# A change to a kernel

A Trainium2 kernel in raw Bass. Each change is traced through the code before it is run; then its result is given, and at the end why.

## The kernel

This version passes the check below. Parts that the changes do not touch are left out, as marked.

~~~python
import concourse.bass as bass
from concourse import mybir
from contextlib import ExitStack
F32 = mybir.dt.float32
F16 = mybir.dt.float16
BF16 = mybir.dt.bfloat16
I32 = mybir.dt.int32
ACT = mybir.ActivationFunctionType
ALU = mybir.AluOpType
AXX = mybir.AxisListType.X
P = 128
LOGP = 7
N = 6250
D = 256
E = 100000
KD = D // P
NB = 50
NP = NB * P
FULL = N // P
TAIL = N - FULL * P
# ... lines 21 to 28 stand in the diff
NEG_SLOPE = 0.2
class Chain:
    def __init__(self, eng, sem):
        self.eng, self.sem, self.base, self.n = eng, sem, 0, 0
    def at(self, base):
        self.base, self.n = base, 0
    def mark(self, ins):
        ins.then_inc(self.sem, 1)
        self.n += 1
    def wait(self):
        self.eng.wait_ge(self.sem, self.base + self.n)
    def __call__(self, ins):
        self.mark(ins)
        self.wait()
class Phase:
    def __init__(self, nc, name):
        self.nc, self.name, self.ctx, self.sems = nc, name, ExitStack(), []
    def __enter__(self):
        self.ctx.__enter__()
        return self
    def __exit__(self, *a):
        if self.sems and a[0] is None:
            with self.nc.Block() as block:
                @block.sync
                def _(sp):
                    for s in self.sems:
                        sp.sem_clear(s)
        return self.ctx.__exit__(*a)
    def sb(self, name, shape, dt=F32):
        return self.ctx.enter_context(self.nc.sbuf_tensor(f"{self.name}_{name}", shape, dt))
    def ps(self, name, shape=(P, 512), dt=F32):
        return self.ctx.enter_context(self.nc.psum_tensor(f"{self.name}_{name}", list(shape), dt))
    def sem(self, name):
        self.sems.append(self.ctx.enter_context(self.nc.semaphore(f"{self.name}_{name}")))
        return self.sems[-1]
    def indirect(self, k, count):
        before = k.indirect_before
        k.indirect_before += 16 * count
        return k.indirect, before
    def gathers(self, k, rounds):
        before = k.hops_before
        k.hops_before += 16 * U * rounds
        return k.hops, before
    def block(self):
        return self.nc.Block()
def constants(nc, k):
    with Phase(nc, "const") as ph:
        made = ph.sem("made")
        with ph.block() as block:
            @block.gpsimd
            def _(pool):
                c = Chain(pool, made)
                c(nc.gpsimd.iota(k.cols[:], [[1, P]], base=0, channel_multiplier=0, allow_small_or_imprecise_dtypes=True))
                c(nc.gpsimd.iota(k.part[:], [[0, 1]], base=0, channel_multiplier=1, allow_small_or_imprecise_dtypes=True))
                c(nc.gpsimd.memset(k.ident[:], 0.0))
                c(nc.gpsimd.affine_select(out=k.ident[:], in_=k.ident[:], compare_op=ALU.not_equal, fill=1.0,
                                          base=0, pattern=[[-1, P]], channel_multiplier=1))
                c(nc.gpsimd.memset(k.ones[:], 1.0))
                c(nc.gpsimd.memset(k.onesf[:], 1.0))
                c(nc.gpsimd.memset(k.before[:], 1.0))
                c(nc.gpsimd.affine_select(out=k.before[:], in_=k.before[:], compare_op=ALU.is_gt, fill=0.0,
                                          base=0, pattern=[[1, P]], channel_multiplier=-1))
def load_rows(nc, x, X):
    with Phase(nc, "load") as ph:
        zeroed, loaded = ph.sem("zeroed"), ph.sem("loaded")
        with ph.block() as block:
            @block.vector
            def _(dve):
                nc.vector.memset(X[:, FULL:NB, :], 0.0).then_inc(zeroed, 1)
            @block.sync
            def _(sp):
                sp.dma_start(X[:, 0:FULL, :], x[0:FULL * P, :].rearrange("(b p) d -> p b d", p=P)).then_inc(loaded, 16)
                sp.wait_ge(zeroed, 1)
                sp.dma_start(X[0:TAIL, FULL, :], x[FULL * P:N, :]).then_inc(loaded, 16)
                sp.wait_ge(loaded, 32)
def store_rows(nc, X, out):
    with Phase(nc, "store") as ph:
        stored = ph.sem("stored")
        with ph.block() as block:
            @block.sync
# ... lines 109 to 150 left out
def sort_items(nc, k, name, bins, prep, C, G, NBIN, TM, TROW, HU, RW, records, pos_out=None, tile_bin=None, prefill=None,
               staged=None, beside=(None, None, None)):
    NG = C // G
    with Phase(nc, name) as ph:
# ... lines 155 to 209 left out
        with ph.block() as block:
# ... lines 211 to 225 left out
            def _(dve):
# ... lines 227 to 239 left out
                while s < NBIN:
                    ch.mark(nc.vector.tensor_copy(incl[:, 1 - cur, 0:s], incl[:, cur, 0:s]))
                    ch(nc.vector.tensor_tensor(incl[:, 1 - cur, s:NBIN], incl[:, cur, s:NBIN], incl[:, cur, 0:NBIN - s], ALU.add))
# ... lines 243 to 260 left out
        with ph.block() as block:
# ... lines 262 to 266 left out
            def _(dve):
# ... lines 268 to 271 left out
                with dve.Fori(0, NG // 2) as i:
                    for j in range(2):
# ... lines 274 to 280 left out
                        ch.mark(nc.vector.tensor_tensor(run[:, 1 - j], run[:, j], tot_ps[j][:, 0:NBIN], ALU.add))
                        ch(nc.vector.tensor_tensor(ranks[:], rank_ps[j][:, 0:G * NBIN].rearrange("p (g b) -> p g b", g=G),
                                                   run[:, j].unsqueeze(1).broadcast_to([P, G, NBIN]), ALU.add))
# ... lines 284 to 294 left out
                ch2(nc.vector.scalar_tensor_tensor(low[:], low[:], float(TROW), high[:], ALU.mult, ALU.add))
# ... lines 296 to 322 left out
        sent, before = ph.indirect(k, C // 2)
# ... lines 324 to 376 left out
class EdgeOrder:
# ... lines 378 to 382 left out
    def plan(self, k, beside=(None, None, None)):
        G = 8
        with Phase(self.nc, f"{self.name}b") as ph:
# ... lines 386 to 388 left out
            self.tb_dram = sort_items(self.nc, k, self.name, bins, EdgePrep(self.nc, self.key, self.other, self.weight),
                                      EC, G, NB, ET, EROW, 8, 4, self.records, prefill=prefill,
                                      staged=(self.places, self.recs), beside=beside)
    def load(self, SRT, tile_block, zero_tail=None):
        nc = self.nc
        with Phase(nc, f"{self.name}l") as ph:
            loaded, zeroed = ph.sem("loaded"), ph.sem("zeroed")
            with ph.block() as block:
                @block.vector
                def _(dve):
                    nc.vector.memset(tile_block[0:1, ET:EROW], 0).then_inc(zeroed, 1)
                    if zero_tail is not None:
                        nc.vector.memset(zero_tail[:, ET:EROW, :], 0.0).then_inc(zeroed, 1)
                @block.sync
                def _(sp):
                    sp.dma_start(SRT[:], self.records.rearrange("(p t) r -> p t r", p=P)).then_inc(loaded, 16)
                    sp.dma_start(tile_block[0:1, 0:ET], self.tb_dram[0:ET].unsqueeze(0)).then_inc(loaded, 16)
# ... lines 406 to 418 left out
        self.before = k.scattered_before
# ... lines 420 to 458 left out
def propagate(nc, k, hop, table, SRT, tile_block, agg):
    with Phase(nc, f"prop{hop}") as ph:
# ... lines 461 to 468 left out
        QUADS = ET // (NS * U)
        assert ET % (NS * U) == 0
        got, before = ph.gathers(k, QUADS)
        with ph.block() as block:
            @block.scalar
            def _(act):
# ... lines 475 to 489 left out
                prep(ET // U, 0)
# ... lines 491 to 514 left out
            def _(dve):
# ... lines 516 to 523 left out
                with dve.Fori(0, QUADS) as i:
                    for r in range(NS):
                        n = NS * i + r
                        blocks = blocks_of(nc, mybir.EngineType.DVE, tile_block, n)
                        for u in range(U):
# ... lines 529 to 532 left out
                            nc.vector.tensor_tensor(agg[:, bass.ds(b, 1), :], agg[:, bass.ds(b, 1), :],
                                                    ps[u][:, 0:D].unsqueeze(1), ALU.add).then_inc(added, 1)
def load_broadcast(nc, sp, dst, src, sem):
    sp.dma_start(dst, src.unsqueeze(0).broadcast_to([P, src.shape[0]])).then_inc(sem, 16)
def gat_tables(nc, k, X, W_src, W_dst, att_src, att_dst, table, atable, QT, beside):
    W8 = D + 2 * HEADS
    with Phase(nc, "gt") as ph:
# ... lines 540 to 558 left out
        with ph.block() as block:
# ... lines 560 to 575 left out
            def _(dve):
# ... lines 577 to 606 left out
                nc.vector.tensor_tensor(As[:], A[:, :, 0:HEADS], sh, ALU.add).then_inc(shifted, 1)
# ... lines 608 to 649 left out
def gat_max(nc, k, atable, SRT, tile_block, AE, QT):
    with Phase(nc, "gm") as ph:
# ... lines 652 to 666 left out
        QUADS = ET // (NS * U)
        assert ET % (NS * U) == 0 and NS * UA % ND == 0
        got, before = ph.gathers(k, QUADS)
        with ph.block() as block:
# ... lines 671 to 677 left out
                    act.wait_ge(got[r], before + i * (16 * U) + 16 * U)
                    for u in range(UA):
                        act.wait_ge(mm, n * U + u + 2 * U - (3 if u >= ND else 4))
                        for h in range(HEADS):
                            nc.scalar.activation(diag[:, (r * UA + u) % ND, h], k.ident[:], ACT.Copy,
                                                 scale=AG[:, r, u, h:h + 1]).then_inc(diags, 1)
                for r in range(NS):
                    index(r, r, None)
                with act.Fori(0, QUADS) as i:
                    for r in range(NS):
                        n = NS * i + r
                        diagonals(n, r, i)
                        act.wait_ge(last_made, n + 1)
                        index(n + NS, r, i)
            @block.gpsimd
            def _(pool):
                with pool.Fori(0, QUADS) as i:
                    for r in range(NS):
                        n = NS * i + r
                        pool.wait_ge(indexed, n + 1)
                        pool.sem_inc(turns)
                        for u in range(U):
                            nc.gpsimd.indirect_dma_start(
                                out=AG[:, r, u, :], out_offset=None, in_=atable[:, :],
                                in_offset=bass.IndirectOffsetOnAxis(ap=idx[:, r, u:u + 1], axis=0)).then_inc(got[r], 16)
            @block.tensor
            def _(pe):
                pe.sem_inc(mm, 2 * U)
                with pe.Fori(0, QUADS) as i:
                    for r in range(NS):
                        n = NS * i + r
                        pe.wait_ge(built, n + 1)
                        for u in range(U):
                            if u < UA:
                                pe.wait_ge(diags, (n * UA + u + 1) * HEADS)
                            else:
                                pe.wait_ge(last_made, n + 1)
                            pe.wait_ge(topped, n * U + u + 1)
                            entries = diag[:, (r * UA + u) % ND] if u < UA else last_diag[:, r % 2]
                            nc.tensor.matmul(ps[u][:, 0:HEADS * P], S[:, r % 2, u, :],
                                             entries.rearrange("p h e -> p (h e)"), start=True, stop=True).then_inc(mm, 1)
            @block.vector
            def _(dve):
                dve.sem_inc(topped, U)
                nc.vector.memset(MX[:], 0.0).then_inc(zeroed, 1)
                dve.wait_ge(zeroed, 1)
                def build(n, r):
                    nc.vector.tensor_tensor(
                        S[:, r % 2], k.cols[:].unsqueeze(1).broadcast_to([P, U, P]),
                        SRT[:, bass.ds(n * U, U), 1].unsqueeze(2).broadcast_to([P, U, P]), ALU.is_equal).then_inc(built, 1)
                def largest(n, u):
                    dve.wait_ge(mm, 2 * U + n * U + u + 1)
                    nc.vector.tensor_reduce(top[:, u], ps[u][:, 0:HEADS * P].rearrange("p (h e) -> p h e", h=HEADS),
                                            AXX, ALU.max).then_inc(topped, 1)
                def enter(n, r, u, b):
                    dve.wait_ge(topped, U + n * U + u + 1)
                    if not (r == 0 and u == 0):
                        dve.wait_ge(maxed, n * U + u)
                    nc.vector.tensor_tensor(MX[:, bass.ds(b, 1), :], MX[:, bass.ds(b, 1), :],
                                            top[:, u].unsqueeze(1), ALU.max).then_inc(maxed, 1)
                build(0, 0)
                with dve.Fori(0, QUADS) as i:
                    for r in range(NS):
                        n = NS * i + r
                        if r % 2 == 0:
                            blocks = blocks_of(nc, mybir.EngineType.DVE, tile_block, n, 2)
                        b = blocks[r % 2 * U:r % 2 * U + U]
                        dve.wait_ge(got[r], before + i * (16 * U) + 16 * U)
                        nc.vector.tensor_tensor(last_diag[:, r % 2], k.ident[:].unsqueeze(1).broadcast_to([P, HEADS, P]),
                                                AG[:, r, UA, :].unsqueeze(2).broadcast_to([P, HEADS, P]), ALU.mult).then_inc(last_made, 1)
                        nc.vector.tensor_copy(AE[:, bass.ds(n * U, U), :], AG[:, r]).then_inc(kept, 1)
                        for u in range(U):
                            largest(n, u)
                            if u:
                                enter(n, r, u - 1, b[u - 1])
                            if u == 2:
                                build(n + 1, r + 1)
                        enter(n, r, U - 1, b[U - 1])
                dve.wait_ge(maxed, ET)
                ch = Chain(dve, step)
# ... lines 758 to 764 stand in the diff
        G = room[:].rearrange("p b d -> p (b d)")[:, 0:NS * U * D].rearrange("p (s u d) -> p s u d", s=NS, u=U)
        idx = ph.sb("idx", [P, NS, U], I32)
        S = ph.sb("S", [P, NS, U, P])
        ST = ph.sb("ST", [P, U, P], BF16)
        Q3 = ph.sb("Q3", [P, NB, 3, 2 * HEADS], BF16)
        rest = ph.sb("rest", [P, NB, 2 * HEADS])
        q = ph.sb("q", [P, U, 2 * HEADS])
        e1 = ph.sb("e1", [P, U, HEADS])
        e2 = ph.sb("e2", [P, U, HEADS])
        e3 = ph.sb("e3", [P, U, HEADS])
        M = ph.sb("M", [P, 2, U, HEADS, HW])
        NO = 4
        NT = 4
        Q = 3 * 2 * HEADS
        psT = [ph.ps(f"T{j}") for j in range(2)]
        psQ = [ph.ps(f"Q{j}") for j in range(2)]
        psO = [ph.ps(f"O{j}") for j in range(NO)]
        indexed, built, mm, added = ph.sem("indexed"), ph.sem("built"), ph.sem("mm"), ph.sem("added")
        zeroed, turns, trans, tcopied = ph.sem("zeroed"), ph.sem("turns"), ph.sem("trans"), ph.sem("tcopied")
# ... lines 784 to 790 stand in the diff
            @block.scalar
            def _(act):
                def index(n, r):
                    nc.scalar.copy(idx[:, r], SRT[:, bass.ds(n * U, U), 0]).then_inc(indexed, 1)
                def take_turned(n):
                    for j, (a, z) in enumerate(((0, NT), (NT, U))):
                        act.wait_ge(trans, 2 * n + j + 1)
                        nc.scalar.copy(ST[:, a:z], psT[j][:, 0:(z - a) * P].rearrange("p (u e) -> p u e", e=P)).then_inc(tcopied, 1)
                def weigh(n, hf):
                    act.wait_ge(logits, n + 1)
                    nc.scalar.activation(M[:, hf, :, :, HD], e3[:], ACT.Exp).then_inc(weighed, 1)
                for r in range(NS):
                    index(r, r)
                take_turned(0)
                weigh(0, 0)
                take_turned(1)
                with act.Fori(0, QUADS) as i:
                    for r in range(NS):
                        n, hf = NS * i + r, r % 2
                        act.wait_ge(msgs, NPART * (n + 1))
                        index(n + NS, r)
                        take_turned(n + 2)
                        weigh(n + 1, 1 - hf)
            @block.gpsimd
            def _(pool):
                with pool.Fori(0, QUADS) as i:
                    for r in range(NS):
                        n = NS * i + r
                        pool.wait_ge(indexed, n + 1)
                        pool.sem_inc(turns)
                        for u in range(U):
                            nc.gpsimd.indirect_dma_start(
                                out=G[:, r, u, :], out_offset=None, in_=table[:, :],
                                in_offset=bass.IndirectOffsetOnAxis(ap=idx[:, r, u:u + 1], axis=0)).then_inc(got[r], 16)
            @block.tensor
            def _(pe):
                def turn(n, r):
                    pe.wait_ge(built, n + 1)
                    for first, last in ((0, NT), (NT, U)):
                        for u in range(first, last):
                            done = nc.tensor.transpose(psT[u // NT][:, (u % NT) * P:(u % NT + 1) * P], S[:, r, u, :], k.ident[:])
                        done.then_inc(trans, 1)
                def ask(n, hf, blocks):
                    for u in range(U):
                        if u in (0, NT):
                            pe.wait_ge(tcopied, 2 * n + 1 + u // NT)
                        last = nc.tensor.matmul(psQ[hf][:, u * Q:(u + 1) * Q], ST[:, u],
                                                Q3[:, bass.ds(blocks[u], 1)].rearrange("p a j q -> p (a j q)"),
                                                start=True, stop=True)
                    last.then_inc(asked, 1)
                def product(n, r, hf, u):
                    pe.wait_ge(msgs, n * NPART + part_of[u] + 1)
                    if u >= NO:
                        pe.wait_ge(added, n * U + u - NO + 1)
                    nc.tensor.matmul(psO[u % NO][:, 0:HEADS * HW], S[:, r, u, :],
                                     M[:, hf, u].rearrange("p h c -> p (h c)"), start=True, stop=True).then_inc(mm, 1)
                turn(0, 0)
                ask(0, 0, blocks_of(nc, mybir.EngineType.PE, tile_block, 0))
                turn(1, 1)
                with pe.Fori(0, QUADS) as i:
                    for r in range(NS):
                        n, hf = NS * i + r, r % 2
                        if hf == 0:
                            blocks = blocks_of(nc, mybir.EngineType.PE, tile_block, n + 1, 2)
                        for u in range(NO):
                            product(n, r, hf, u)
                        ask(n + 1, 1 - hf, blocks[hf * U:hf * U + U])
                        for u in range(NO, U):
                            product(n, r, hf, u)
                        turn(n + 2, (r + 2) % NS)
            @block.vector
            def _(dve):
                ch = Chain(dve, zeroed)
                ch.mark(nc.vector.memset(acc[:], 0.0))
                ch(nc.vector.tensor_copy(Q3[:, :, 0], QT[:]))
                ch(nc.vector.tensor_tensor(rest[:], QT[:], Q3[:, :, 0], ALU.subtract))
                ch(nc.vector.tensor_copy(Q3[:, :, 1], rest[:]))
                ch(nc.vector.tensor_tensor(rest[:], rest[:], Q3[:, :, 1], ALU.subtract))
                ch(nc.vector.tensor_copy(Q3[:, :, 2], rest[:]))
                SPLIT = ch.n
                def build(n, r):
                    nc.vector.tensor_tensor(
                        S[:, r], k.cols[:].unsqueeze(1).broadcast_to([P, U, P]),
                        SRT[:, bass.ds(n * U, U), 1].unsqueeze(2).broadcast_to([P, U, P]), ALU.is_equal).then_inc(built, 1)
                def edge_logits(n, hf):
                    def whole():
                        dve.wait_ge(asked, n + 1)
                        ch.at(4 * n + SPLIT)
                        ch.mark(nc.vector.tensor_reduce(q[:], psQ[hf][:, 0:U * Q].rearrange("p (u j q) -> p u q j", u=U, j=3),
                                                        AXX, ALU.add))
                    def plus():
                        ch.wait()
                        ch.mark(nc.vector.tensor_tensor(e1[:], AE[:, bass.ds(n * U, U), :], q[:, :, 0:HEADS], ALU.add))
                    def leaky():
                        ch.wait()
                        ch.mark(nc.vector.scalar_tensor_tensor(e2[:], e1[:], NEG_SLOPE, e1[:], ALU.mult, ALU.max))
                    def minus():
                        ch.wait()
                        ch.mark(nc.vector.tensor_tensor(e1[:], e2[:], q[:, :, HEADS:2 * HEADS], ALU.subtract))
                    def guard():
                        ch.wait()
                        nc.vector.tensor_scalar_min(e3[:], e1[:], 0.0).then_inc(logits, 1)
                    return whole, plus, leaky, minus, guard
                for n in range(2):
                    build(n, n)
                for step in edge_logits(0, 0):
                    step()
                with dve.Fori(0, QUADS) as i:
                    for r in range(NS):
                        n, hf = NS * i + r, r % 2
                        def message(j):
                            a, z = PARTS[j]
                            nc.vector.tensor_tensor(
                                M[:, hf, a:z, :, 0:HD].rearrange("p u h c -> p (u h) c"),
                                G[:, r, a:z].rearrange("p u (h c) -> p (u h) c", h=HEADS),
                                M[:, hf, a:z, :, HD:HW].rearrange("p u h c -> p (u h) c").broadcast_to([P, (z - a) * HEADS, HD]),
                                ALU.mult).then_inc(msgs, 1)
                        def add(u):
                            b = blocks[hf * U + u]
                            dve.wait_ge(mm, n * U + u + 1)
                            dve.wait_ge(added, n * U + u) if u or r else None
                            a = acc[:, bass.ds(b, 1), :, :].rearrange("p a h c -> p a (h c)")
                            nc.vector.tensor_tensor(a, a, psO[u % NO][:, 0:HEADS * HW].unsqueeze(1), ALU.add).then_inc(added, 1)
                        if hf == 0:
                            blocks = blocks_of(nc, mybir.EngineType.DVE, tile_block, n, 2)
                        dve.wait_ge(weighed, n + 1)
                        dve.wait_ge(got[r], before + i * (16 * U) + 16 * U)
                        whole, plus, leaky, minus, guard = edge_logits(n + 1, 1 - hf)
                        message(0)
                        message(1)
                        add(0)
                        message(2)
                        add(1)
                        add(2)
                        add(3)
                        build(n + 2, (r + 2) % NS)
                        whole()
                        add(4)
                        plus()
                        add(5)
                        leaky()
                        add(6)
                        minus()
                        guard()
def gat_finish(nc, k, x, X, acc, bias, gamma, beta, prelu, beside):
    with Phase(nc, "gf") as ph:
        vec = ph.sb("vec", [P, 4, D])
        den = ph.sb("den", [P, NB, HEADS])
        XL = ph.sb("XL", [P, NB, D])
        loaded, step, made = ph.sem("loaded"), ph.sem("step"), ph.sem("made")
        returned = ph.sem("returned")
        norm = RowNorm(nc, ph, XL)
        row = lambda j: vec[:, j].unsqueeze(1).broadcast_to([P, NB, D])
        with ph.block() as block:
            @block.sync
            def _(sp):
                for j, v in enumerate((bias, gamma, beta, prelu)):
                    load_broadcast(nc, sp, vec[:, j, :], v, loaded)
                sp.dma_start(X[:, 0:LENT, :], x[0:LENT * P, :].rearrange("(b p) d -> p b d", p=P)).then_inc(returned, 16)
            @block.gpsimd
            def _(pool):
                beside(pool)
            @block.scalar
            def _(act):
                norm.root(act)
            @block.vector
            def _(dve):
                ch = Chain(dve, step)
                ch(nc.vector.tensor_scalar_max(den[:], acc[:, :, :, HD], 1e-16))
                ch(nc.vector.reciprocal(den[:], den[:]))
                for h in range(HEADS):
                    ch.mark(nc.vector.tensor_tensor(XL[:, :, h * HD:(h + 1) * HD], acc[:, :, h, 0:HD],
                                                    den[:, :, h:h + 1].broadcast_to([P, NB, HD]), ALU.mult))
                ch.wait()
                dve.wait_ge(loaded, 64)
                ch(nc.vector.tensor_tensor(XL[:], XL[:], row(0), ALU.add))
                norm.all(dve, ch, XL)
                ch(nc.vector.tensor_tensor(XL[:], XL[:], row(1), ALU.mult))
                ch(nc.vector.tensor_tensor(XL[:], XL[:], row(2), ALU.add))
                neg = acc[:].rearrange("p b h c -> p (b h c)")[:, 0:NB * D].rearrange("p (b d) -> p b d", b=NB)
                ch(nc.vector.scalar_tensor_tensor(neg, XL[:], 0.0, row(3), ALU.min, ALU.mult))
                ch(nc.vector.scalar_tensor_tensor(XL[:], XL[:], 0.0, neg, ALU.max, ALU.add))
                dve.wait_ge(returned, 16)
                ch(nc.vector.tensor_tensor(X[:], X[:], XL[:], ALU.add))
def gat_layer(nc, k, x, X, src, dst, W_src, W_dst, att_src, att_dst, bias, gamma, beta, prelu, later):
    table = nc.dram_tensor("gat_table", [NP, D], F32, kind="Internal").ap()
    atable = nc.dram_tensor("gat_atable", [NP, HEADS], F32, kind="Internal").ap()
    order = EdgeOrder(nc, "sd", dst, src, None)
    with Phase(nc, "gat") as ph:
        QT = ph.sb("QT", [P, NB, 2 * HEADS])
        order.plan(k)
        with Phase(nc, "sc") as ps:
            scatter = Scatter(nc, k, ps, order, 0, EC, 8)
            gat_tables(nc, k, X, W_src, W_dst, att_src, att_dst, table, atable, QT, lambda pool: scatter.piece(pool, 13))
            later.plan(k, (lambda pool: scatter.piece(pool, 1), lambda pool: scatter.piece(pool, 4),
                           lambda pool: scatter.piece(pool, 18)))
            with ps.block() as block:
                @block.gpsimd
                def _(pool):
                    scatter.piece(pool, scatter.rounds)
                    scatter.close(pool)
        acc = ph.sb("acc", [P, NB, HEADS, HW])
        with Phase(nc, "edges") as pe:
            SRT, tbk, AE = pe.sb("SRT", [P, EROW, 4]), pe.sb("tbk", [1, EROW], I32), pe.sb("AE", [P, EROW, HEADS])
            order.load(SRT, tbk, zero_tail=AE)
            gat_max(nc, k, atable, SRT, tbk, AE, QT)
            gat_sum(nc, k, table, SRT, tbk, AE, QT, acc, X)
        with Phase(nc, "sc2") as ps:
            scatter = Scatter(nc, k, ps, later, 0, WITH_FINISH, 6)
            gat_finish(nc, k, x, X, acc, bias, gamma, beta, prelu, lambda pool: scatter.piece(pool, scatter.rounds))
            with ps.block() as block:
                @block.gpsimd
                def _(pool):
                    scatter.close(pool)
NE = 8
TOPK = 2
HID = 1024
KH = HID // P
MC = NB * TOPK
MU = 2
MT = (P * MC + NE * (P - 1)) // P // MU * MU + MU
BANK = 512
BPART = 32
BROWS = 2 * BPART + NE
TILE_HU = 5
# ... lines 1016 to 1019 left out
class ItemPrep:
# ... lines 1021 to 1024 left out
    def compute(self, ph, dve, ch, loaded, bins, rec):
# ... lines 1026 to 1029 left out
        ch(nc.vector.tensor_scalar(node[:], self.k.cols[:, 0:NB], float(P), self.k.part[:, 0:1], ALU.mult, ALU.add))
        for j in range(TOPK):
            ch.mark(nc.vector.tensor_copy(rec[:, j * NB:(j + 1) * NB, 0], node[:]))
def moe_route(nc, k, X, Wr, br, table, expert, weight, beside):
    with Phase(nc, "mr") as ph:
# ... lines 1035 to 1051 left out
        with ph.block() as block:
# ... lines 1053 to 1063 left out
            def _(dve):
# ... lines 1065 to 1094 left out
                for j in range(TOPK):
                    ch(nc.vector.reduce_max(m[:, j], Pr[:], AXX))
                    ch(nc.vector.tensor_tensor(eq[:], Pr[:], wide(m[:, j]), ALU.is_equal))
                    ch(nc.vector.tensor_scalar(L[:], iota, -1.0, float(NE), ALU.mult, ALU.add))
                    ch(nc.vector.tensor_tensor(eq[:], eq[:], L[:], ALU.mult))
                    ch(nc.vector.reduce_max(s[:], eq[:], AXX))
                    ch(nc.vector.tensor_scalar(expert[:, j], s[:], -1.0, float(NE), ALU.mult, ALU.add))
                    if j + 1 < TOPK:
                        ch(nc.vector.tensor_tensor(eq[:], iota, wide(expert[:, j]), ALU.is_equal))
                        ch(nc.vector.scalar_tensor_tensor(Pr[:], eq[:], -2.0, Pr[:], ALU.mult, ALU.add))
                ch(nc.vector.tensor_tensor(s[:], m[:, 0], m[:, 1], ALU.add))
# ... lines 1106 to 1133 left out
def moe_experts(nc, k, table, slots, tile_bin, tb_dram, ln_g, ln_b, W1, b1, W2, b2, Y, later):
    with Phase(nc, "me") as ph:
# ... lines 1136 to 1150 left out
        with Phase(nc, "mef") as pf:
# ... lines 1152 to 1159 left out
            with ph.block() as block:
# ... lines 1161 to 1181 left out
                def _(dve):
# ... lines 1183 to 1197 left out
                    for n in range(NHB):
                        ch.mark(nc.vector.tensor_tensor(bias[:, n * BANK:(n + 1) * BANK], psH[n][0:NE, :],
                                                        bias[:, n * BANK:(n + 1) * BANK], ALU.add))
# ... lines 1201 to 1232 left out
        got, before = ph.indirect(k, MT // 2)
# ... lines 1234 to 1398 left out
def moe_combine(nc, k, X, Y, where, weight):
    with Phase(nc, "mc") as ph:
# ... lines 1401 to 1404 left out
        got, before = ph.indirect(k, NB // 2 * TOPK)
        with ph.block() as block:
# ... lines 1407 to 1427 left out
            def _(dve):
                with dve.Fori(0, NB // 2) as i:
                    for j in range(2):
# ... lines 1431 to 1435 left out
                        nc.vector.tensor_tensor(T[:, j, 0], T[:, j, 0], T[:, j, 1], ALU.add).then_inc(first, 1)
                        dve.wait_ge(first, b + 1)
                        nc.vector.tensor_tensor(X[:, bass.ds(b, 1)], X[:, bass.ds(b, 1)], T[:, j, 0].unsqueeze(1), ALU.add).then_inc(added, 1)
# ... lines 1439 to 1466 left out
def hop_transform(nc, k, hop, X, agg, table, WnT, WsT, bn, bs):
    first_hop, last_hop = hop == 0, hop == HOPS - 1
    PAIRS = NB // 2
    with Phase(nc, f"ht{hop}") as ph:
# ... lines 1471 to 1484 left out
        with ph.block() as block:
# ... lines 1486 to 1497 left out
            def _(dve):
# ... lines 1499 to 1502 left out
                def rows(i):
# ... lines 1504 to 1508 left out
                    else:
                        dve.wait_ge(exped, i + 1)
                        nc.vector.scalar_tensor_tensor(xs[:, i % 2], ex[:, i % 2], -1.0, agg[:, 2 * i:2 * i + 2],
                                                       ALU.add, ALU.max).then_inc(ready, 2)
                def keep(n):
                    dve.wait_ge(prods, n + 1)
                    if last_hop:
                        nc.vector.tensor_tensor(X[:, n], X[:, n], psS[n % 2][:, 0:D], ALU.add).then_inc(kept, 1)
                    else:
                        nc.vector.tensor_tensor(agg[:, n], psS[n % 2][:, 0:D], b[:, 0], ALU.add).then_inc(kept, 1)
# ... lines 1519 to 1522 left out
                nc.vector.tensor_tensor(b[:, 0], b[:, 0], b[:, 1], ALU.add).then_inc(biased, 1)
# ... lines 1524 to 1529 left out
                if last_hop:
                    nc.vector.tensor_tensor(X[:], X[:], b[:, 0].unsqueeze(1).broadcast_to([P, NB, D]), ALU.add).then_inc(biased, 1)
# ... lines 1532 to 1621 left out
def lstm_layer(nc, k, X, U, V, b):
    with Phase(nc, "ls") as ph:
# ... lines 1624 to 1638 left out
        with Phase(nc, "lp") as pp:
            Us, Vs = (pp.sb(n, [P, KD, M6, P]) for n in ("U", "V"))
# ... lines 1641 to 1652 left out
            with pp.block() as block:
# ... lines 1654 to 1659 left out
                def _(dve):
# ... lines 1661 to 1695 left out
                    ch(nc.vector.tensor_scalar(ex[:, 1:2], ex[:, 0:1], -1.0, 254.0 + FP16_TOP, ALU.mult, ALU.add))
                    ch(nc.vector.tensor_scalar(ex[:, 0:1], ex[:, 1:2], -1.0, 254.0, ALU.mult, ALU.add))
# ... lines 1698 to 1749 left out
        with Phase(nc, "lr") as pr:
# ... lines 1751 to 1762 left out
            with pr.block() as block:
# ... lines 1764 to 1833 left out
                def _(dve):
# ... lines 1835 to 1840 left out
                    with dve.Fori(0, N // BODY) as i:
                        for s in range(BODY):
                            t, e = i * BODY + s, s % 2
                            for m in range(KD):
# ... lines 1845 to 1847 left out
                                nc.vector.tensor_tensor_scan(c[m][:, 0:2], tg[:, e, m, :], one_hc[:, m, :], 1.0, ALU.mult, ALU.add).then_inc(cell[m], 1)
# ... lines 1849 to 1860 left out
        with Phase(nc, "lf") as pf:
# ... lines 1862 to 1864 left out
            with pf.block() as block:
# ... lines 1866 to 1891 left out
                def _(dve):
                    with dve.Fori(0, NB // 2) as i:
                        for j in range(2):
                            dve.wait_ge(trans, 2 * i + j + 1)
                            nc.vector.tensor_tensor(X[:, bass.ds(2 * i + j, 1)], X[:, bass.ds(2 * i + j, 1)],
                                                    psT[j][:, 0:D].unsqueeze(1), ALU.add).then_inc(added, 1)
# ... lines 1898 to 1904 left out
        self.before = ph.sb("before", [P, P], BF16)
# ... lines 1906 to 1946 left out
~~~

## The check

Each version is built for the chip and then run in the instruction-level simulator with its race detector on. The run must end, and the outputs must be finite and agree with the reference within bounds. A version can fail by a data race, a semaphore race, a deadlock, NaN or inf, wrong values, a read of memory that it has not written, or a refusal by the build. The simulator fills memory that was never written with NaN and refuses most reads of bytes that still belong to an earlier tile.

## Change 1, to the kernel above

~~~diff
--- before.py
+++ after.py
@@ -21,8 +21,8 @@
 LN_EPS = 1e-5
 EC = 784
 ELAST = E - (P - 1) * EC
-U = 7
-ET = 840
+U = 8
+ET = 832
 EROW = ET + 4 * U
 HEADS = 4
 HD = D // HEADS
@@ -758,7 +758,7 @@
                 ch(nc.vector.tensor_tensor(lk[:], MX[:], QT[:, :, 0:HEADS], ALU.add))
                 ch(nc.vector.scalar_tensor_tensor(QT[:, :, HEADS:2 * HEADS], lk[:], NEG_SLOPE, lk[:], ALU.mult, ALU.max))
 HW = HD + 1
-LENT = 28
+LENT = 32
 def gat_sum(nc, k, table, SRT, tile_block, AE, QT, acc, room):
     with Phase(nc, "gs") as ph:
         NS = 4
@@ -784,7 +784,7 @@
         asked, logits, weighed, msgs = ph.sem("asked"), ph.sem("logits"), ph.sem("weighed"), ph.sem("msgs")
         QUADS = ET // (NS * U)
         got, before = ph.gathers(k, QUADS)
-        PARTS = ((0, 2), (2, 4), (4, 7))
+        PARTS = ((0, 2), (2, 4), (4, 8))
         part_of = [next(j for j, (a, z) in enumerate(PARTS) if a <= u < z) for u in range(U)]
         NPART = len(PARTS)
         with ph.block() as block:
~~~

### Trace

1. Hunks in order.
 - Hunk 1: `U` 7→8, `ET` 840→832. `EROW = ET + 4 * U` goes 868→864. This touches gather counts, `SRT`, `tile_block`, `AE`, `S`, `ST`, `M`, `G`, the `ps[u]` banks in `gat_max` and `propagate`, and every semaphore count with a factor U.
 - Hunk 2: `LENT` 28→32, the blocks of `X` reloaded in `gat_finish`.
 - Hunk 3: the third part of `PARTS` becomes (4, 8), which changes `part_of` and the message slices.

2. Is ET large enough? Each of 50 blocks wastes at most 127 slots: (100000 + 50·127)/128 = 830.9, so, the padding items apart, at most 830 tiles are needed, and they fit in 832. How the padding items are binned is left out. 832 % (4·8) = 0, so QUADS = 26 and the last n is 103. The last `index(n + NS, r)` reads columns 856..863, inside EROW = 864. The last `build(n + 2, ...)` reads 840..847, also inside.

3. Does `G` fit in its borrowed room? `NS * U * D` = 8192 floats out of 50·256 = 12800 in `X`. That is exactly 32 blocks, and `LENT = 32` reloads exactly those, with `dve.wait_ge(returned, 16)` before the final add. Closed.

4. SBUF in `gat_sum`, per partition: X 51200, acc 52000, SRT and AE 13824 each, tbk 3456, S 16384, M 16640, ST 2048, Q3 2400, QT and rest 1600 each, small tiles under 1 KiB. About 176 KB plus a few KiB of constants stays below the roughly 208 KiB the Trainium skill (SBUF page) calls usable.

5. PSUM in `gat_sum`: psT 2, psQ 2, psO 4, eight banks as before. The second half of the transposes now fills (8−4)·128 = 512 floats, exactly one bank. psQ holds 8·24 = 192. In `gat_max`, `ps[u]` needs eight banks for u = 0..7; its allocation is left out, as is that of `propagate`. Eight is the number of banks, so those alone fit.

6. `gat_max` counts. UA, NS and ND are in left-out lines; the single `AG[:, r, UA, :]` suggests UA = U−1 = 7. With ND = 4 and NS = 4, 28 % 4 = 0. Diagonal slot reuse for u < 4 goes back to u+3 of n−1, whose matmul makes mm = 16 + 8(n−1) + u + 4 = 16 + 8n + u − 4, matching `n * U + u + 2 * U - 4`. For u ≥ 4 the count is 16 + 8n + u − 3, also matching. The loops `for u in range(U)` and `enter(n, r, U - 1, b[U - 1])` follow U, so `maxed` ends at 104·8 = 832 = ET. Nothing fails here on the printed lines.

7. `gat_sum` messages. NPART stays 3; `part_of` is [0,0,1,1,2,2,2,2]; `message(2)` covers 4:8. Product 7 waits for msgs ≥ 3n+3, which that message supplies. PE issues `for u in range(NO, U)`, hence u = 4..7, eight `mm` increments per n.

8. Does the Vector body add all eight products? Its calls are literal: `add(0)`, `add(1)`, `add(2)`, `add(3)`, `add(4)`, `add(5)`, `add(6)`, then `minus()` and `guard()`. There is no `add(7)`, and no hunk adds one. Each n therefore increments `added` seven times.

9. By hand, n = 0 (r = 0): `add(0)` skips its `added` wait. add(1)..add(6) wait for 1..6, and `added` ends at 7. PE product(0,7) waits for added ≥ 7 − 4 + 1 = 4 and passes, writing psO[3]; mm = 8, and nobody reads that result.
 n = 1 (r = 1): messages 0 and 1 are issued and product(1,0) raises mm to 9. `add(0)` passes `dve.wait_ge(mm, 9)` and reaches `dve.wait_ge(added, n * U + u) if u or r else None`, which is added ≥ 8. `added` is 7, and its only incrementer is this same `add` on this same queue.

10. Can another engine free it? PE does products 1,0 and 1,1, then product(1,2) waits for msgs ≥ 5, supplied by message(1), which is already issued. product(1,3) likewise passes. `ask(2, ...)` may run, then product(1,4) waits for msgs ≥ 6 from `message(2)`, which stands behind the blocked `add(0)`. Its other wait, added ≥ 9, is unreachable too. ACT waits at `act.wait_ge(msgs, NPART * (n + 1))` = 6. Pool stalls once `indexed` stops. The block never ends.

11. Is there an earlier race? product(1,3) overwrites psO[3] after product(0,7), both on PE, whose matmuls complete in program order; the earlier `add(3)` is covered by product(0,7)'s wait for added ≥ 4. No conflict precedes the stall.

12. Remaining risk: `blocks_of(..., 2)` now fetches 16 values rather than 14, and its body is left out, so a register refusal cannot be checked. The missing eighth add is certain on every schedule and stops the second trip of the first quad in `gat_sum`. The forecast is a hang.

Verdict before the run: it deadlocks (chance of passing: 2 in 100).

### Result

The version deadlocked.

~~~text
DeadlockException: Deadlock detected!
simulate(): machine quiescent with 5 timeline(s) still parked — deadlock:
  Core 0: DVE waits for an instruction of its own.
  The program has branches, so an instruction said to be still to come may never run.
  Core 0: DVE is stuck at I-35804 (FusedRegOps, just before kernel.py:913): gs_added (Sem175) is 7 and must be >= 8. DVE I-4402 (TensorTensor, kernel.py:913) adds 1 on each pass of its loop, and DVE is stuck in that loop at I-35804; 27 more instructions would add to it.
  Core 0: PL is stuck at I-3601 (EventSemaphore, just before kernel.py:822): gs_indexed (Sem172) is 5 and must be >= 6. ACT I-3454 (TensorCopy, kernel.py:794) adds 1 on each pass of its loop, and ACT is stuck in that loop at I-35733; 3 more instructions would add to it.
  Core 0: SP is stuck at I-4922 (EventSemaphore, just before kernel.py:55): barrier_Pool_Activation_PE_DVE_SP_release (Sem97) is 0 and must be >= 1. PL I-4925 (EventSemaphore) would add 4, but comes 58 instructions after I-3601, where PL is stuck; 43 more instructions would add to it.
  Core 0: PE is stuck at I-4024 (RegisterAlu, just before kernel.py:845): gs_msgs (Sem183) is 5 and must be >= 6. DVE I-4397 (TensorTensor, kernel.py:903) adds 1 on each pass of its loop, and DVE is stuck in that loop at I-35804; 11 more instructions would add to it.
  ... the rest is left out
~~~

## Trying a fix

Steps 8 and 9 found this fault. `gs_added` is 7 and must be >= 8 because DVE stands at `add(0)` of n = 1, after only `add(0)` to `add(6)` of n = 0. PE's `gs_msgs` 5 against 6 follows. A repair must supply `add(7)` in every round.

~~~diff
--- before.py
+++ after.py
@@ -932,4 +932,5 @@
                         add(6)
                         minus()
+                        add(7)
                         guard()
 def gat_finish(nc, k, x, X, acc, bias, gamma, beta, prelu, beside):
~~~

Eight adds per n now match `n * U + u`. `add(7)` waits for mm of 8n + 8; product 7 needs added of 8n + 4 and `message(2)`, both issued earlier. The next write of psO[3] waits for `message(1)` of n + 1, queued behind `add(7)`, the same relation as psO[2] had to `add(6)`. The build took 16 block values, but `blocks[15]` is first used here. Left-out lines of `propagate` remain the main risk. Chance of passing: 87 in 100.

The patched version passed the check.

The run confirms that the eighth add ends the hang and that values and races are clean in the simulator; the patched version was not run on a chip. The patch is a cure and gives up no part of the change. The forecast's "`blocks[15]` is first used here" holds only for the Vector body of `gat_sum`: the tensor queue already passes `blocks[hf * U:hf * U + U]` to `ask`. The `LENT` and `PARTS` hunks were not tested alone.

## Why change 1 failed

The rule comes from the code: a wait needs enough increments that can still be issued. In `gat_sum` the waits on `added` count by `U`, while the Vector body spells its adds out by hand. In the kernel before the change, `U = 7` matched the seven written adds. A chip is not run, but the arithmetic of the semaphores is the same there, so it would hang.

The trace in hindsight. Steps 8 to 10 decided it, and they hold: the missing eighth add, the wait that it leaves short, and the engines held behind it.

Step 6 assumed a value for UA and took ND and the NS of `gat_max` as 4, though their lines are left out, and steps 2, 5 and 12 noted left-out padding, bank allocations and `blocks_of`. The pass of the patched version settles in the simulator that the memory, the banks and the 16-value fetch are accepted, and that the tile count is enough for the inputs drawn. The values of UA, ND and the NS of `gat_max` stay unprinted.

To carry over. When an unroll constant such as `U` changes, count the calls written out by hand in each loop body against every semaphore wait that multiplies by that constant.
